# A change to a kernel

A Trainium2 kernel in raw Bass. Each change is traced through the code before it is run; then its result is given, and at the end why.

## The inputs

From the reference program:

~~~python
kernel_name = 'mk_macaron_d1_jaxref_r8_1c9702'
_drawn_inputs = setup_inputs
def setup_inputs(seed: int=0):
    np.random.seed(seed)
    _w = jnp.asarray
    def _L0_attn_setup():
        import jax, jax.numpy as jnp
        import numpy as np
        DIM_Q = 128
        DIM_K = 128
        DIM_V = 128
        OUT_DIM = 128
        B, N = (4, 256)
        def _layer_norm(h, gamma, beta, eps=1e-05):
            mu = jnp.mean(h, axis=-1, keepdims=True)
            var = jnp.mean(jnp.square(h - mu), axis=-1, keepdims=True)
            return (h - mu) * jax.lax.rsqrt(var + eps) * gamma + beta
        key = jax.random.key(seed)
        ks = jax.random.split(key, 8)
        s_in = 1.0 / np.sqrt(DIM_Q)
        s_v = 1.0 / np.sqrt(DIM_V)
        return {'x': jax.random.normal(ks[0], (B, N, DIM_Q), dtype=jnp.float32), 'Wq': jax.random.normal(ks[1], (DIM_Q, DIM_K), dtype=jnp.float32) * s_in, 'Wk': jax.random.normal(ks[2], (DIM_Q, DIM_K), dtype=jnp.float32) * s_in, 'Wv': jax.random.normal(ks[3], (DIM_Q, DIM_V), dtype=jnp.float32) * s_in, 'Wfc': jax.random.normal(ks[4], (DIM_V, OUT_DIM), dtype=jnp.float32) * s_v, 'bfc': jax.random.normal(ks[5], (OUT_DIM,), dtype=jnp.float32) * 0.02, 'gamma': jnp.ones((DIM_V,), dtype=jnp.float32), 'beta': jnp.zeros((DIM_V,), dtype=jnp.float32)}
    _L0_attn_in = _L0_attn_setup()
    def _L0_ffn_setup():
        import jax, jax.numpy as jnp
        import numpy as np
        TOP_K = 2
        EPS = 1e-09
        key = jax.random.key(seed)
        ks = jax.random.split(key, 6)
        B, T, D, H, E = (4, 256, 128, 256, 8)
        x = jax.random.normal(ks[0], (B, T, D), dtype=jnp.float32)
        Wg = jax.random.normal(ks[1], (E, D), dtype=jnp.float32) * 0.02
        W1 = jax.random.normal(ks[2], (E, 2 * H, D), dtype=jnp.float32) * 0.02
        b1 = jax.random.normal(ks[3], (E, 2 * H), dtype=jnp.float32) * 0.02
        Wo = jax.random.normal(ks[4], (D, H), dtype=jnp.float32) * 0.02
        bo = jax.random.normal(ks[5], (D,), dtype=jnp.float32) * 0.02
        return {'x': x, 'Wg': Wg, 'W1': W1, 'b1': b1, 'Wo': Wo, 'bo': bo}
    _L0_ffn_in = _L0_ffn_setup()
    _d = {'L0_attn_x': _L0_attn_in['x'], 'L0_attn_Wq': _L0_attn_in['Wq'], 'L0_attn_Wk': _L0_attn_in['Wk'], 'L0_attn_Wv': _L0_attn_in['Wv'], 'L0_attn_Wfc': _L0_attn_in['Wfc'], 'L0_attn_bfc': _L0_attn_in['bfc'], 'L0_attn_gamma': _L0_attn_in['gamma'], 'L0_attn_beta': _L0_attn_in['beta'], 'L0_ffn_Wg': _L0_ffn_in['Wg'], 'L0_ffn_W1': _L0_ffn_in['W1'], 'L0_ffn_b1': _L0_ffn_in['b1'], 'L0_ffn_Wo': _L0_ffn_in['Wo'], 'L0_ffn_bo': _L0_ffn_in['bo']}
    _x0 = _d['L0_attn_x']
    _d['L0_attn_x'] = jax.random.normal(jax.random.fold_in(jax.random.key(seed), 1), (4, 1024, 128), dtype=_x0.dtype)
    del _x0
    return _d
def setup_inputs(seed=0):
    import zlib
    import numpy as np
    out = dict(_drawn_inputs(seed))
    spreads = {'L0_attn_gamma': (1.0, 0.2), 'L0_attn_beta': (0.0, 0.1)}
    factors = {'L0_attn_bfc': 3.532,
     'L0_ffn_Wg': 3.706,
     'L0_ffn_W1': 3.194,
     'L0_ffn_b1': 8.0,
     'L0_ffn_Wo': 3.161}
    for name, (base, spread) in spreads.items():
        noise = np.random.default_rng([zlib.crc32(name.encode()), seed]).standard_normal(out[name].shape)
        drawn = base * np.exp(spread * noise) if base else spread * noise
        out[name] = jnp.asarray(drawn.astype(out[name].dtype))
    for name, factor in factors.items():
        out[name] = (out[name] * factor).astype(out[name].dtype)
    return out
~~~

## The kernel

This version passes the check below. Parts that the changes do not touch are left out, as marked.

~~~python
from contextlib import ExitStack
import concourse.bass as bass
from concourse import mybir
F32 = mybir.dt.float32
F32R = mybir.dt.float32r
U32 = mybir.dt.uint32
ALU = mybir.AluOpType
ACT = mybir.ActivationFunctionType
AX = mybir.AxisListType
P = 128
LN_EPS = 1e-05
TOPK_EPS = 1e-09
MASKED = -1e30
RING = 4
CREDIT = 1
class Chain:
    def __init__(self, eng, sem):
        self.eng, self.sem, self.base, self.n = eng, sem, 0, 0
    def step(self, ins):
        ins.then_inc(self.sem, 1)
        self.n += 1
    def wait(self):
        self.eng.wait_ge(self.sem, self.base + self.n)
def wait_for(eng, sem, count):
    if not (isinstance(count, int) and count <= 0):
        eng.wait_ge(sem, count)
def pT_count(n):
    return sum(t // 4 + 1 for t in range(max(n, 0)))
def pv_before(g):
    n = 0
    while pT_count(n + 1) <= g:
        n += 1
    return n + 1
SIDE = {(4, 0): ("xT", 0), (5, 0): ("q", 0), (5, 1): ("k", 0), (6, 0): ("xT", 1), (6, 1): ("yT", 0),
        (7, 0): ("v", 0), (7, 1): ("fc", 0), (8, 0): ("q", 1), (8, 2): ("k", 1), (9, 2): ("v", 1),
        (10, 1): ("yT", 1), (11, 1): ("fc", 1)}
PROJECTIONS = [("q", 0), ("k", 0), ("v", 0), ("q", 1), ("k", 1), ("v", 1)]
OWN = ("yT", "fc")
AHEAD = 4
def macaron_kernel(nc, x_in, wq, wk, wv, wfc, bfc, gamma, beta, wg, w1, b1, wo, bo, out):
    B, N, D = x_in.shape
    E, H2, _ = w1.shape
    H = H2 // 2
    HC = H // P
    TILES = B * N // P
    MT = 4
    MACROS = TILES // MT
    BT = N // P
    SCALE = 1.0 / float(D) ** 0.5
# ... lines 50 to 52 left out
    with ExitStack() as ctx:
        def sb(name, shape, dt=F32):
            return ctx.enter_context(nc.sbuf_tensor(name, shape, dt))
        def ps(name, shape):
            return ctx.enter_context(nc.psum_tensor(name, shape, F32))
        def sem(name):
            return ctx.enter_context(nc.semaphore(name))
# ... lines 60 to 95 left out
        b_stats = sb("b_stats", [P, TILES, 6])
# ... lines 97 to 124 left out
        bo_comb = sb("bo_comb", [P, MT, D])
        resid = sb("resid", [P, 2, MT, D])
        q_h = sb("q_h", [P, N], F32R)
        q_l = sb("q_l", [P, N], F32R)
        k_h = sb("k_h", [P, 2 * N], F32R)
        k_l = sb("k_l", [P, 2 * N], F32R)
        v_h = sb("v_h", [P, 2 * BT * D], F32R)
        v_l = sb("v_l", [P, 2 * BT * D], F32R)
        v_f = sb("v_f", [P, 2 * BT * D])
        row_max = sb("row_max", [P, BT])
        neg_max = sb("neg_max", [P, BT])
        row_sum = sb("row_sum", [P, BT])
        row_inv = sb("row_inv", [P, BT])
        probs = w1_rows[:, 0:2 * BT, :].rearrange("p (a t) d -> p a (t d)", a=2)
        pT_h = sb("pT_h", [P, 4, MT * P], F32R)
# ... lines 140 to 154 left out
        ps_y = ps("ps_y", [P, 512])
# ... lines 156 to 165 left out
        S = {n: sem(n) for n in names}
# ... lines 167 to 180 left out
        def pool_rstd(pool, chain, var, eps_out, result, done):
            n = var.shape[1]
            chain.step(pool.tensor_tensor(eps_out, var, ln_eps[:, 0:n], ALU.add))
            chain.wait()
            pool.tensor_tensor(result, eps_out, minus_half[:, 0:n], ALU.pow).then_inc(done, 1)
        def ffn_steps(phase, step, chain, loop):
# ... lines 187 to 205 left out
        def attention_steps(step, chain, loop):
            for n in range(AHEAD):
                step(n + BT, -1, True)
            start = chain.n if chain else 0
            with loop(0, B - 1) as b:
                if chain:
                    per = chain_per_attention[chain.sem.name]
                    chain.base, chain.n = start + b * per, 0
                for n in range(AHEAD, AHEAD + BT):
                    step(n, b, True)
                if chain:
                    assert chain.n == per, (chain.sem.name, chain.n)
            if chain:
                chain.base, chain.n = 0, start + (B - 1) * per
            for n in range(AHEAD, BT):
                step(n, B - 1, False)
        chain_per_loop = {"dve_chain": 2 * 17 + 8, "pool_chain": 8 * 3 + 2 * 2}
        chain_per_attention = {"dve_chain": 8 + 8 + 8, "pool_chain": 2 + 2}
        def at(n, b):
            return (b + 1, n - BT) if n >= BT else (b, n)
        def before_attention(tg, nxt):
            return nxt is None and tg < TILES
        def after_attention(tg):
            return isinstance(tg, int) and tg in (TILES, TILES + 1)
        def begun(b):
            return not (isinstance(b, int) and b < 0)
        def slot(b, size):
            return (b % 2) * size
        def side_unit(n, b, more, place):
            u = SIDE.get((n, place))
            if u and begun(b) and (more or u[0] in OWN):
                return u, (b if u[0] in OWN else b + 1)
            return None
        def part(t, lo, n):
            return t[:, lo:lo + n] if isinstance(lo, int) else t[:, bass.ds(lo, n)]
        @block.gpsimd
        def _(pool):
# ... lines 243 to 259 left out
            def prep(mg):
                pool.wait_ge(S["stat_done"], mg + 1)
                wait_for(pool, S["xn_done"], mg)
                pool.tensor_tensor(var_eps[:, :], mean_var[:, :, 1], ln_eps[:, 0:MT], ALU.add)
                chain.step(pool.tensor_tensor(neg_mean[:, :], mean_var[:, :, 0], minus_one[:, :], ALU.mult))
                chain.wait()
                chain.step(pool.tensor_tensor(rstd[:, :], var_eps[:, :], minus_half[:, 0:MT], ALU.pow))
                chain.wait()
                pool.tensor_tensor(shift[:, :], neg_mean[:, :], rstd[:, :], ALU.mult).then_inc(S["rstd_done"], 1)
            def residual(k, tg, tile):
                pool.wait_ge(S["bo_done"], tg + 1)
                wait_for(pool, S["x_done"], CREDIT + tg - 2)
                xt = x[:, tile:tile + 1, :] if isinstance(tile, int) else x[:, bass.ds(tile, 1), :]
                t = k % MT
                pool.tensor_tensor(resid[:, (k // MT) % 2, t:t + 1, :], xt, bo_comb[:, t:t + 1, :], ALU.add)\
                    .then_inc(S["resid_done"], 1)
            prep(0)
            for c in (0, 2):
                lo, hi = c * 2 * MT, (c + 1) * 2 * MT
                pool.wait_ge(S["last_col"], c + 1)
                pool.tensor_tensor(w1_rows[:, lo:hi, 0:D - 1], w1_rows[:, lo:hi, 0:D - 1],
                                   last_col[:, lo:hi, None].to_broadcast([P, hi - lo, D - 1]),
                                   ALU.subtract).then_inc(S["w1_sub_pool"], 1)
            def batches_rstd(lo, hi, count):
                pool.wait_ge(S["a_stat"], count)
                pool_rstd(pool, chain, b_mean_var[:, lo:hi, 1], b_var_eps[:, lo:hi], b_rstd[:, lo:hi], S["a_rstd"])
            def make_step(phase):
                def step(k, tg, mg, nxt):
                    residual(k, tg, tg - phase * TILES)
                    g = gated[:, k % 2]
                    for e in range(2, E, 2):
                        pool.wait_ge(S["gated_done"], E * tg + e + 2)
                        chain.step(pool.tensor_tensor(g[:, 0:2, :], g[:, 0:2, :], g[:, e:e + 2, :], ALU.add))
                        chain.wait()
                    wait_for(pool, S["gT_done"], CREDIT + tg - 1)
                    pool.tensor_tensor(g_sum[:, k % 2, :], g[:, 0, :], g[:, 1, :], ALU.add)\
                        .then_inc(S["gsum_done"], 1)
                    if k % MT == 0 and nxt is not None:
                        prep(mg + 1)
                    if k == MT and before_attention(tg, nxt):
                        batches_rstd(0, BT, 1)
                return step
            ffn_steps(0, make_step(0), chain, pool.Fori)
            def half_norm(b, j):
# ... lines 304 to 307 left out
                chain.step(pool.tensor_tensor(xn_half[:, j, :, :], rows,
                                              mean[:, :, None].to_broadcast([P, MT, D]), ALU.subtract))
                chain.wait()
                pool.tensor_tensor(xn_half[:, j, :, :], xn_half[:, j, :, :],
                                   inv[:, :, None].to_broadcast([P, MT, D]), ALU.mult).then_inc(S["a_xn"], 1)
            def v_sum(b, j):
                pool.wait_ge(S["pj_lo"], CREDIT + 6 * b + 3 * j + 3)
                pool.wait_ge(S["xa_done"], CREDIT + (2 * b - 2 if not isinstance(b, int) else max(2 * b - 2, 0)))
                lo = slot(b, BT * D) + j * MT * D
                pool.tensor_tensor(part(v_f, lo, MT * D), part(v_h, lo, MT * D).bitcast(F32),
                                   part(v_l, lo, MT * D).bitcast(F32), ALU.add).then_inc(S["vf_done"], 1)
            def add_bfc(b, j):
                wait_for(pool, S["xa_done"], CREDIT + 2 * b + j)
                pool.tensor_tensor(x_bfc[:, :, :], x[:, bass.ds(b * BT + j * MT, MT), :],
                                   bfc_rows[:, None, :].to_broadcast([P, MT, D]), ALU.add)\
                    .then_inc(S["xb_done"], 1)
            def y_rstd_of(b, j):
                pool.wait_ge(S["y_stat"], 2 * b + j + 1)
                wait_for(pool, S["yn_done"], CREDIT + 2 * b + j)
                pool_rstd(pool, chain, y_mean_var[:, :, 1], y_var_eps[:, :], y_rstd[:, :], S["y_rs"])
            def step_a(n, b, more):
                if n == 4 and more:
                    half_norm(b + 1, 0)
                    half_norm(b + 1, 1)
                if n == 4:
                    y_rstd_of(b, 0)
                    if not more:
                        prep(MACROS)
                    add_bfc(b, 0)
                if n == 7 and more:
                    v_sum(b + 1, 0)
                if n == 8 and begun(b):
                    y_rstd_of(b, 1)
                    add_bfc(b, 1)
                if n == 10 and begun(b):
                    v_sum(b + 1, 1)
            v_sum(0, 0)
            v_sum(0, 1)
            batches_rstd(BT, TILES, 2)
            pool.wait_ge(S["a_rstd"], 2)
            pool.wait_ge(S["x_done"], CREDIT + TILES)
            attention_steps(step_a, chain, pool.Fori)
            y_rstd_of(B - 1, 1)
            add_bfc(B - 1, 1)
            ffn_steps(1, make_step(1), chain, pool.Fori)
        @block.scalar
        def _(act):
# ... lines 355 to 366 left out
            def xh(mg, parity):
                act.wait_ge(S["xT_done"], mg + 1)
                if not (isinstance(mg, int) and mg < 2):
                    act.wait_ge(S["h_done"], CREDIT + 4 * E * (mg - 1))
                act.activation(xT_h[:, parity, :], ps_t[:, :], ACT.Copy).then_inc(S["xh_done"], 1)
# ... lines 372 to 381 left out
            def sigmoids(mg):
                act.wait_ge(S["below_done"], mg + 1)
                wait_for(act, S["comb_done"], mg)
                act.activation(sig_pos[:, :, :], below_max[:, :, :], ACT.Sigmoid)
                act.activation(sig_neg[:, :, :], below_max[:, :, :], ACT.Sigmoid, scale=-1.0)\
                    .then_inc(S["sig_done"], 1)
            def bo_part(k, tg, mg):
                if k % MT == 0:
                    act.wait_ge(S["comb_done"], mg + 1)
                wait_for(act, S["resid_done"], CREDIT + tg - 1)
                t = k % MT
                act.activation(bo_comb[:, t, :], bo_rows[:, :], ACT.Copy, scale=comb_sum[:, (k // MT) % 2, t:t + 1])\
                    .then_inc(S["bo_done"], 1)
            def gh(tg):
                act.wait_ge(S["gT_done"], CREDIT + tg + 1)
                wait_for(act, S["y_done"], CREDIT + tg)
                act.activation(gT_h[:, :], ps_g[:, 0:HC * P], ACT.Copy).then_inc(S["gh_done"], 1)
            def step(k, tg, mg, nxt):
                for e in range(E):
                    n = E * tg + e
                    act.wait_ge(S["h_done"], CREDIT + n + 1)
                    wait_for(act, S["gated_done"], n - RING + 1)
                    act.activation(gate[:, e % RING, :], ps_h[:, e % RING, H:2 * H], ACT.Sigmoid)\
                        .then_inc(S["gate_done"], 1)
                    if e == 1:
                        bo_part(k, tg, mg)
                    if e == 6 and k > 0:
                        gh(tg - 1)
                    if nxt is not None:
                        if k % MT == 1 and e > MT:
                            normalise(mg + 1, nxt * MT, e - MT - 1)
                            if e == E - 1:
                                normalise(mg + 1, nxt * MT, MT - 1)
                        if k % MT == 2 and e == 3:
                            xh(mg + 1, (k // MT + 1) % 2)
                        if k % MT == 3 and e == 3:
                            sigmoids(mg + 1)
                    elif before_attention(tg, nxt) and (k, e) in ((6, 4), (7, 3), (7, 6)):
                        first({(6, 4): ("xT", 0), (7, 3): ("q", 0), (7, 6): ("k", 0)}[k, e])
                    if after_attention(tg) and (k, e) == (0, 7):
                        side(("yT", 1), B - 1)
            def side(u, b, bank=ps_t[:, :]):
                what, j = u
                if what == "xT":
                    act.wait_ge(S["a_xT"], 2 * b + j + 1)
                    wait_for(act, S["pj_done"], CREDIT + 6 * b)
                    act.activation(xT_h[:, j, :], bank, ACT.Copy).then_inc(S["a_xh"], 1)
                elif what == "yT":
                    act.wait_ge(S["yT_done"], CREDIT + 2 * b + j + 1)
                    wait_for(act, S["fc_done"], CREDIT + 2 * b + j)
                    act.activation(yT_h[:, :], bank, ACT.Identity, bias=beta_col[:, :], scale=gamma_col[:, :])\
                        .then_inc(S["yh_done"], 1)
                else:
                    u = PROJECTIONS.index((what, j))
                    act.wait_ge(S["pj_done"], CREDIT + 6 * b + u + 1)
                    if what == "q":
                        wait_for(act, S["sc_done"], BT * b - (4 if j == 0 else 0))
                        dst = q_h[:, j * 512:(j + 1) * 512]
                    else:
                        wait_for(act, S["pv_done"], CREDIT + BT * (b - 1))
                        if what == "v":
                            wait_for(act, S["vf_done"], CREDIT + 2 * (b - 1))
                        dst = part(k_h if what == "k" else v_h, slot(b, N) + j * 512, 512)
                    act.activation(dst, bank, ACT.Copy).then_inc(S["pj_hi"], 1)
            def exp_tile(b, i):
                act.wait_ge(S["max_done"], BT * b + i + 1)
                wait_for(act, S["pT_done"], CREDIT + 12 * b + (pT_count(i - 1) if i >= 2 else pT_count(i + 7) - 12))
                wait_for(act, S["yrow_done"], CREDIT + BT * b + (i - BT + 1 if i < AHEAD else 0))
                keys = (i + 1) * P
                s = ps_h[:, 2 * (i % 2):2 * (i % 2) + 2, :].rearrange("p a c -> p (a c)")[:, 0:keys]
                act.activation(probs[:, i % 2, 0:keys], s, ACT.Exp, bias=neg_max[:, i:i + 1], scale=SCALE,
                               accum_out=row_sum[:, i:i + 1]).then_inc(S["exp_done"], 1)
            def pT_high(b, i):
                for c in range(i // 4 + 1):
                    g = pT_count(i) + c
                    w = min(4, i + 1 - 4 * c) * P
                    act.wait_ge(S["pT_done"], CREDIT + 12 * b + g + 1)
                    wait_for(act, S["pv_done"], CREDIT + BT * b + (pv_before(g - 4) if g >= 4 else
                                                                  pv_before(g + 8) - BT))
                    act.activation(pT_h[:, g % 4, 0:w], ps_p[g % 2][:, 0:w], ACT.Copy).then_inc(S["ph_done"], 1)
            def step_a(n, b, more):
                if n + 1 < BT or more:
                    exp_tile(*at(n + 1, b))
                early, *later = (side_unit(n, b, more, place) for place in range(3))
                if early:
                    side(*early)
                pT_high(*at(n, b))
                if n == 5 and not more:
                    for t in range(MT):
                        normalise(MACROS, 0, t)
                for unit in later:
                    if unit and unit[0][0] != "fc":
                        side(*unit)
                if n == 6 and not more:
                    xh(MACROS, 0)
            def first(u):
                if u[0] == "xT":
                    act.wait_ge(S["h_done"], CREDIT + MT * E * (MACROS - 1 + u[1]))
                side(u, 0, first_bank[u])
# ... lines 481 to 514 left out
        def _(pe):
            for name in ("gT_done", "h_done", "y_done", "pj_done", "pv_done", "pT_done", "fc_done", "yT_done"):
                pe.sem_inc(S[name], CREDIT)
            def product(dst, a_h, a_l, b_h, b_l, masked=None):
                pe.matmul(dst, a_h, b_h, start=True, stop=False)
                if masked is not None:
                    pe.matmul(masked, ident_r[:, :], causal_r[:, :], start=False, stop=False)
                pe.matmul(dst, a_h, b_l, start=False, stop=False)
                return pe.matmul(dst, a_l, b_h, start=False, stop=True)
            def transpose_rows(rows, done):
                for t in range(MT):
                    last = pe.transpose(ps_t[:, t * P:(t + 1) * P], rows(t), ident[:, :])
                last.then_inc(done, 1)
            def xT(mg):
                pe.wait_ge(S["xn_done"], mg + 1)
                wait_for(pe, S["xl_done"], mg)
                transpose_rows(lambda t: xn[:, t, :], S["xT_done"])
            def router(mg, parity):
                pe.wait_ge(S["xl_done"], mg + 1)
                wait_for(pe, S["lgc_done"], mg)
                for t in range(MT):
                    x_h, x_l = (rows[:, parity, t * P:(t + 1) * P] for rows in (xT_h, xT_l))
                    lo = 2 * E * t
                    pe.matmul(ps_lg[:, lo:lo + 2 * E], x_h, wg_hl[:, :], start=True, stop=False)
                    last = pe.matmul(ps_lg[:, lo:lo + E], x_l, wg_h, start=False, stop=True)
                last.then_inc(S["lg_done"], 1)
            def gT(k, tg):
                pe.wait_ge(S["gsum_done"], CREDIT + tg + 1)
                wait_for(pe, S["gl_done"], CREDIT + tg)
                for c in range(HC):
                    last = pe.transpose(ps_g[:, c * P:(c + 1) * P], g_sum[:, k % 2, c * P:(c + 1) * P], ident[:, :])
                last.then_inc(S["gT_done"], 1)
# ... lines 547 to 556 left out
            def step(k, tg, mg, nxt):
                for e in range(E):
                    n = E * tg + e
                    wait_for(pe, S["gated_done"], n - RING + 1)
                    if k == 0 and isinstance(tg, int) and tg == 0:
                        pe.wait_ge(S["w_lo"], min(e + RING + 1, E))
                    ts = slice((k % MT) * P, (k % MT + 1) * P)
                    product(ps_h[:, e % RING, :], xT_h[:, (k // MT) % 2, ts], xT_l[:, (k // MT) % 2, ts],
                            w1_h[:, e, :], w1_l[:, e, :]).then_inc(S["h_done"], 1)
                    if e == 2 and k > 1:
                        down(tg - 2)
                    if nxt is not None:
                        if k % MT == 2 and e == 2:
                            xT(mg + 1)
                        if k % MT == 3 and e == 0:
                            router(mg + 1, (k // MT + 1) % 2)
                    if e == 6 and k > 0:
                        gT(k - 1, tg - 1)
                    if before_attention(tg, nxt) and (k, e) in ((6, 1), (6, 6), (7, 2), (7, 5)):
                        first({(6, 1): ("xT", 0), (6, 6): ("xT", 1), (7, 2): ("q", 0), (7, 5): ("k", 0)}[k, e])
                    if after_attention(tg) and (k, e) == (0, 7):
                        bank_free(("yT", 1), B - 1, False)
                        side(("yT", 1), B - 1)
                    if after_attention(tg) and (k, e) == (1, 4):
                        bank_free(("fc", 1), B - 1, False)
                        side(("fc", 1), B - 1)
                if after_attention(tg) and k == 1:
                    read_out(("fc", 1), B - 1)
# ... lines 585 to 594 left out
            def bank_free(u, b, more):
                order = [v for v in SIDE.values() if more or v[0] in OWN]
                if u == ("fc", 0) and not more:
                    pe.wait_ge(S["xl_done"], MACROS + 1)
                elif u == order[0]:
                    read_out(PROJECTIONS[-1], b)
                    wait_for(pe, S["xa_done"], CREDIT + 2 * b)
                else:
                    before = order[order.index(u) - 1]
                    read_out(before, b if before[0] in OWN else b + 1)
            def side(u, b, bank=ps_t[:, :]):
                what, j = u
                if what in ("xT", "yT"):
                    if what == "xT":
                        if isinstance(b, int):
                            pe.wait_ge(S["first_xn"], j + 1)
                        else:
                            pe.wait_ge(S["a_xn"], 2 * b + j - 1)
                        source = xn_half[:, j]
                    else:
                        pe.wait_ge(S["yn_done"], CREDIT + 2 * b + j + 1)
                        source = yn
                    for t in range(MT):
                        last = pe.transpose(bank[:, t * P:(t + 1) * P], source[:, t, :], ident[:, :])
                    last.then_inc(S["a_xT" if what == "xT" else "yT_done"], 1)
                    return
                if what == "fc":
                    pe.wait_ge(S["yl_done"], CREDIT + 2 * b + j + 1)
                    rows_h, rows_l, n, done = yT_h, yT_l, 3, S["fc_done"]
                else:
                    pe.wait_ge(S["a_xl"], 2 * b + j + 1)
                    rows_h, rows_l, n, done = xT_h[:, j, :], xT_l[:, j, :], "qkv".find(what), S["pj_done"]
                if what in ("v", "fc"):
                    for t in range(MT):
                        ts = slice(t * P, (t + 1) * P)
                        last = product(bank[:, ts], rows_h[:, ts], rows_l[:, ts], sq_h[:, n, :], sq_l[:, n, :])
                else:
                    last = product(bank[:, :], sq_h[:, n, :], sq_l[:, n, :], rows_h, rows_l)
                last.then_inc(done, 1)
# ... lines 634 to 653 left out
            def pv(b, i):
                wait_for(pe, S["yrow_done"], CREDIT + BT * b + i)
                pe.wait_ge(S["pj_lo"], CREDIT + 6 * b + (3 if i < MT else 6))
                for kb in range(i + 1):
                    g = pT_count(i) + kb // 4
                    if kb % 4 == 0:
                        pe.wait_ge(S["pl_done"], 12 * b + g + 1)
                    o = (kb % 4) * P
                    a_h, a_l = pT_h[:, g % 4, o:o + P], pT_l[:, g % 4, o:o + P]
                    lo = slot(b, N) + kb * D
                    pe.matmul(ps_y[:, 0:D], a_h, part(v_h, lo, D), start=kb == 0, stop=False)
                    pe.matmul(ps_y[:, 0:D], a_h, part(v_l, lo, D), start=False, stop=False)
                    last = pe.matmul(ps_y[:, 0:D], a_l, part(v_h, lo, D), start=False, stop=kb == i)
                last.then_inc(S["pv_done"], 1)
            def step_a(n, b, more):
                def side_at(place):
                    unit = side_unit(n, b, more, place)
                    if unit:
                        bank_free(unit[0], b, more)
                        side(*unit)
                side_at(0)
                probs_T(*at(n, b))
                if n + 2 < BT or more:
                    scores(*at(n + 2, b))
                side_at(1)
                if (n != BT or begun(b)):
                    pv(*at(n - 1, b))
                side_at(2)
                if n == 6 and not more:
                    read_out(("yT", 0), b)
                    xT(MACROS)
            def first(u):
                if u == ("xT", 0):
                    pe.wait_ge(S["xl_done"], MACROS)
                elif u == ("xT", 1):
                    pe.wait_ge(S["lgc_done"], MACROS)
                elif u == ("q", 0):
                    pe.wait_ge(S["sq_hi"], 3)
                    pe.wait_ge(S["sq_lo"], 1)
                elif u in (("k", 0), ("v", 0)):
                    read_out(PROJECTIONS[PROJECTIONS.index(u) - 1], 0)
                elif u[0] in "qk":
                    pe.wait_ge(S["gated_done"], E * TILES)
                side(u, 0, first_bank[u])
# ... lines 698 to 739 left out
        def _(dve):
            chain = Chain(dve, S["dve_chain"])
            for name in ("gl_done", "x_done", "yrow_done", "xa_done", "yn_done", "pj_lo", "yt_done", "yl_done"):
                dve.sem_inc(S[name], CREDIT)
            def low(dst, src, high, done):
                dve.tensor_tensor(dst, src, high.bitcast(F32), ALU.subtract).then_inc(done, 1)
            def tile_of_x(t, cols=D):
                return x[:, t:t + 1, 0:cols] if isinstance(t, int) else x[:, bass.ds(t, 1), 0:cols]
            def statistics(mg, tile0, t):
                if t < MT:
                    chain.step(dve.bn_stats(stats[:, t, :], tile_of_x(tile0 + t)))
                    return
                chain.wait()
                wait_for(dve, S["rstd_done"], mg)
                dve.tensor_copy(wait_carrier[:, :], stats[:, 0, 0:1])
# ... lines 755 to 765 left out
            def route(part_no, mg, parity):
                if part_no == 1:
                    dve.wait_ge(S["lg_done"], mg + 1)
                    both = ps_lg[:, 0:2 * MT * E].rearrange("p (t h e) -> p t h e", t=MT, h=2)
                    chain.step(dve.tensor_copy(logits[:, :, :], both[:, :, 0, :]))
                    chain.wait()
                    dve.tensor_tensor(logits[:, :, :], logits[:, :, :], both[:, :, 1, :], ALU.add)\
                        .then_inc(S["lgc_done"], 1)
                    dve.wait_ge(S["lgc_done"], mg + 1)
                    dve.tensor_copy(wait_carrier[:, :], logits[:, 0, 0:1])
                    for t in range(MT):
                        ins = dve.max(top8[:, t, :], logits[:, t, :])
                    chain.step(ins)
                elif part_no == 2:
                    wait_for(dve, S["sig_done"], mg)
                    chain.wait()
                    dve.tensor_tensor(below_max[:, :, :], logits[:, :, :], top8[:, :, 0:1].to_broadcast([P, MT, E]),
                                      ALU.subtract).then_inc(S["below_done"], 1)
                    for t in range(MT):
                        ins = dve.max_index(top_at[:, t, :], top8[:, t, :], logits[:, t, :])
                    chain.step(ins)
                elif part_no == 3:
                    chain.wait()
                    chain.step(dve.tensor_tensor(is_first[:, :, :], expert_no[:, :, :],
                                                 top_at[:, :, 0:1].to_broadcast([P, MT, E]), ALU.is_equal))
                    chain.step(dve.tensor_tensor(is_second[:, :, :], expert_no[:, :, :],
                                                 top_at[:, :, 1:2].to_broadcast([P, MT, E]), ALU.is_equal))
                elif part_no == 4:
                    chain.wait()
                    chain.step(dve.tensor_tensor(chosen[:, :, :], is_first[:, :, :], is_second[:, :, :], ALU.add))
                elif part_no == 5:
                    dve.wait_ge(S["sig_done"], mg + 1)
                    chain.step(dve.reciprocal(expo[:, :, :], sig_neg[:, :, :]))
                elif part_no == 6:
                    chain.wait()
                    chain.step(dve.tensor_tensor(exp_all[:, :, :], expo[:, :, :], sig_pos[:, :, :], ALU.mult))
                elif part_no == 7:
                    chain.wait()
                    chain.step(dve.tensor_reduce(z_all[:, :], exp_all[:, :, :], AX.X, ALU.add))
                    chain.step(dve.tensor_tensor(exp_top[:, :, :], exp_all[:, :, :], chosen[:, :, :], ALU.mult))
                elif part_no == 8:
                    chain.wait()
                    chain.step(dve.tensor_reduce(z_top[:, :], exp_top[:, :, :], AX.X, ALU.add))
                elif part_no == 9:
                    chain.wait()
                    chain.step(dve.scalar_tensor_tensor(out=z_den[:, :], in0=z_all[:, :], scalar=TOPK_EPS,
                                                        in1=z_top[:, :], op0=ALU.mult, op1=ALU.add))
                elif part_no == 10:
                    chain.wait()
                    chain.step(dve.reciprocal(z_inv[:, :], z_den[:, :]))
                elif part_no == 11:
                    chain.wait()
                    dve.scalar_tensor_tensor(out=comb[:, parity, :, :], in0=exp_top[:, :, :], scalar=0.5,
                                             in1=z_inv[:, :, None].to_broadcast([P, MT, E]),
                                             op0=ALU.mult, op1=ALU.mult)
                    dve.scalar_tensor_tensor(out=comb_sum[:, parity, :], in0=z_top[:, :], scalar=0.5,
                                             in1=z_inv[:, :], op0=ALU.mult, op1=ALU.mult)\
                        .then_inc(S["comb_done"], 1)
            def g_low(tg):
                dve.wait_ge(S["gh_done"], tg + 1)
                low(gT_l[:, :], ps_g[:, 0:HC * P], gT_h[:, :], S["gl_done"])
            def finish_low(k, tg):
                dve.wait_ge(S["y_done"], CREDIT + tg + 1)
                dve.wait_ge(S["resid_done"], CREDIT + tg + 1)
                rows = resid[:, (k // MT) % 2, k % MT, :]
                chain.step(dve.tensor_tensor(rows, ps_y[:, D:2 * D], rows, ALU.add))
            def finish(k, tile):
                chain.wait()
                dve.tensor_tensor(tile_of_x(tile), ps_y[:, None, 0:D],
                                  resid[:, (k // MT) % 2, k % MT:k % MT + 1, :], ALU.add).then_inc(S["x_done"], 1)
            def finished_statistics(tile):
                dve.wait_ge(S["x_done"], CREDIT + tile + 1)
                dst = b_stats[:, tile:tile + 1, :] if isinstance(tile, int) else b_stats[:, bass.ds(tile, 1), :]
                dve.bn_stats(dst, tile_of_x(tile)).then_inc(S["x_stat"], 1)
            def make_step(phase):
                def step(k, tg, mg, nxt):
                    if k % MT == 0:
                        dve.wait_ge(S["comb_done"], mg + 1)
                    wait_for(dve, S["gsum_done"], CREDIT + tg - 1)
                    for e in range(E):
                        dve.wait_ge(S["gate_done"], E * tg + e + 1)
                        dve.scalar_tensor_tensor(
                            out=gated[:, k % 2, e, :], in0=ps_h[:, e % RING, 0:H],
                            scalar=comb[:, (k // MT) % 2, k % MT, e:e + 1],
                            in1=gate[:, e % RING, :], op0=ALU.mult, op1=ALU.mult).then_inc(S["gated_done"], 1)
                        if nxt is not None:
                            parity = (k // MT + 1) % 2
                            if k % MT == 0 and e <= MT:
                                statistics(mg + 1, nxt * MT, e)
                            if k % MT == 2 and e in (5, 6):
                                x_low(mg + 1, parity, e - 5)
                            if k % MT == 3:
                                for part_no in ((), (1,), (2,), (3,), (4, 5), (6, 7), (8,), (9, 10, 11))[e]:
                                    route(part_no, mg + 1, parity)
                        if e == 6 and k > 0:
                            g_low(tg - 1)
                        if e == 4 and k > 1:
                            finish_low(k - 2, tg - 2)
                        if e == 5 and k > 1:
                            finish(k - 2, tg - 2 - phase * TILES)
                        if e == 7 and k > 1 and phase == 0:
                            finished_statistics(tg - 2)
                        if phase == 0 and k == 0 and e == E - 1:
                            dve.wait_ge(S["sq_hi"], 1)
                            low(sq_l[:, :, :], sq_raw[:, :, :], sq_h[:, :, :], S["sq_lo"])
                        if before_attention(tg, nxt):
                            if (k, e) == (4, 0):
                                mean_variance(0, BT)
                            if (k, e) in ((5, 5), (5, 7), (6, 1), (6, 3)):
                                first_norm({(5, 5): 0, (5, 7): 2, (6, 1): 4, (6, 3): 6}[k, e])
                            if (k, e) in ((6, 6), (7, 4), (7, 7)):
                                first({(6, 6): ("xT", 0), (7, 4): ("q", 0), (7, 7): ("k", 0)}[k, e])
                        if after_attention(tg) and (k, e) == (0, 7):
                            side(("yT", 1), B - 1)
                        if after_attention(tg) and (k, e) == (1, 6):
                            side(("fc", 1), B - 1)
                return step
            def mean_variance(lo, hi):
                dve.wait_ge(S["x_stat"], hi)
                dve.tensor_copy(wait_carrier[:, :], b_stats[:, lo, 0:1])
                for t in range(lo, hi):
                    last = dve.bn_aggr(b_mean_var[:, t, :], b_stats[:, t, :])
                last.then_inc(S["a_stat"], 1)
            def first_norm(t0):
                dve.wait_ge(S["a_rstd"], 1)
                for t in (t0, t0 + 1):
                    ins = dve.tensor_scalar(xn_half[:, t // MT, t % MT, :], x[:, t, :], b_mean_var[:, t, 0:1],
                                            b_rstd[:, t:t + 1], ALU.subtract, ALU.mult)
                if t0 % MT == 2:
                    ins.then_inc(S["first_xn"], 1)
            def first(u):
                side(u, 0, first_bank[u])
            def side(u, b, bank=ps_t[:, :]):
                what, j = u
                if what == "xT":
                    dve.wait_ge(S["a_xh"], 2 * b + j + 1)
                    low(xT_l[:, j, :], bank, xT_h[:, j, :], S["a_xl"])
                elif what == "yT":
                    dve.wait_ge(S["yh_done"], CREDIT + 2 * b + j + 1)
                    wait_for(dve, S["yl_done"], CREDIT + 2 * b + j)
                    dve.tensor_scalar(yT[:, :], bank, gamma_col[:, :], beta_col[:, :], ALU.mult, ALU.add)\
                        .then_inc(S["yt_done"], 1)
                    dve.wait_ge(S["yt_done"], CREDIT + 2 * b + j + 1)
                    low(yT_l[:, :], yT[:, :], yT_h[:, :], S["yl_done"])
                elif what == "fc":
                    finish_x(b, j)
                else:
                    n = PROJECTIONS.index(u)
                    dve.wait_ge(S["pj_hi"], 6 * b + n + 1)
                    if what == "q":
                        hi, lo = (t[:, j * 512:(j + 1) * 512] for t in (q_h, q_l))
                    else:
                        pair = (k_h, k_l) if what == "k" else (v_h, v_l)
                        hi, lo = (part(t, slot(b, N) + j * 512, 512) for t in pair)
                    low(lo, bank, hi, S["pj_lo"])
            def maximum(b, i):
                dve.wait_ge(S["sc_done"], BT * b + i + 1)
                keys = (i + 1) * P
                s = ps_h[:, 2 * (i % 2):2 * (i % 2) + 2, :].rearrange("p a c -> p (a c)")[:, 0:keys]
                chain.step(dve.tensor_reduce(row_max[:, i:i + 1], s, AX.X, ALU.max))
                chain.wait()
                dve.tensor_scalar(neg_max[:, i:i + 1], row_max[:, i:i + 1], -SCALE, None, ALU.mult)\
                    .then_inc(S["max_done"], 1)
            def pT_low(b, i):
                for c in range(i // 4 + 1):
                    g = pT_count(i) + c
                    w = min(4, i + 1 - 4 * c) * P
                    dve.wait_ge(S["ph_done"], 12 * b + g + 1)
                    low(pT_l[:, g % 4, 0:w], ps_p[g % 2][:, 0:w], pT_h[:, g % 4, 0:w], S["pl_done"])
            def rows(b, i):
                dve.wait_ge(S["exp_done"], CREDIT + BT * b + i + 1)
                chain.step(dve.reciprocal(row_inv[:, i:i + 1], row_sum[:, i:i + 1]))
                chain.wait()
                dve.wait_ge(S["pv_done"], CREDIT + BT * b + i + 1)
                dve.wait_ge(S["vf_done"], CREDIT + 2 * b + i // MT + 1)
                dve.scalar_tensor_tensor(out=y[:, i, :], in0=ps_y[:, 0:D], scalar=row_inv[:, i:i + 1],
                                         in1=part(v_f, slot(b, N) + i * D, D), op0=ALU.mult, op1=ALU.add)\
                    .then_inc(S["yrow_done"], 1)
                dve.wait_ge(S["yrow_done"], CREDIT + BT * b + i + 1)
                chain.step(dve.bn_stats(y_stats[:, i % MT, :], y[:, i, :]))
                if i % MT == MT - 1:
                    chain.wait()
                    dve.tensor_copy(wait_carrier[:, :], y_stats[:, 0, 0:1])
                    for t in range(MT):
                        last = dve.bn_aggr(y_mean_var[:, t, :], y_stats[:, t, :])
                    last.then_inc(S["y_stat"], 1)
            def y_norm(b, j):
                dve.wait_ge(S["y_rs"], 2 * b + j + 1)
                wait_for(dve, S["yT_done"], CREDIT + 2 * b + j)
                for t in range(MT):
                    last = dve.tensor_scalar(yn[:, t, :], y[:, j * MT + t, :], y_mean_var[:, t, 0:1],
                                             y_rstd[:, t:t + 1], ALU.subtract, ALU.mult)
                last.then_inc(S["yn_done"], 1)
            def finish_x(b, j):
                dve.wait_ge(S["fc_done"], CREDIT + 2 * b + j + 1)
                dve.wait_ge(S["xb_done"], 2 * b + j + 1)
                dve.tensor_tensor(x[:, bass.ds(b * BT + j * MT, MT), :],
                                  ps_t[:, :].rearrange("p (t d) -> p t d", t=MT), x_bfc[:, :, :], ALU.add)\
                    .then_inc(S["xa_done"], 1)
            def step_a(n, b, more):
                def side_at(place):
                    unit = side_unit(n, b, more, place)
                    if unit:
                        side(*unit)
                side_at(0)
                pT_low(*at(n, b))
                if n + 2 < BT or more:
                    maximum(*at(n + 2, b))
                side_at(1)
                if (n != BT or begun(b)):
                    rows(*at(n - 1, b))
                if n == 5 or n == 9 and begun(b):
                    y_norm(b, (n - 5) // 4)
                side_at(2)
                if not more:
                    if n == 4:
                        for t in range(MT + 1):
                            statistics(MACROS, 0, t)
                    if n == 6:
                        for half in range(2):
                            x_low(MACROS, 0, half)
# ... lines 987 to 1033 left out
            maximum(0, 0)
            finish_low(7, TILES - 1)
            finish(7, TILES - 1)
            maximum(0, 1)
            finished_statistics(TILES - 2)
            finished_statistics(TILES - 1)
            mean_variance(BT, TILES)
            attention_steps(step_a, chain, dve.Fori)
            for part_no in range(1, 5):
                route(part_no, MACROS, 0)
            rows(B - 1, BT - 1)
            for part_no in range(5, 12):
                route(part_no, MACROS, 0)
# ... lines 1047 to 1053 left out
_INS = ["L0_attn_x", "L0_attn_Wq", "L0_attn_Wk", "L0_attn_Wv", "L0_attn_Wfc", "L0_attn_bfc", "L0_attn_gamma",
        "L0_attn_beta", "L0_ffn_Wg", "L0_ffn_W1", "L0_ffn_b1", "L0_ffn_Wo", "L0_ffn_bo"]
def kernel(**inputs):
# ... lines 1057 to 1062 left out
    for name in _INS:
        a = _np.ascontiguousarray(inputs[name])
        arrays[f"in_{name}_dram"] = a
        args.append(nc.dram_tensor(f"in_{name}_dram", a.shape, _mybir.dt.from_np(a.dtype), kind="ExternalInput").ap())
    shape = inputs["L0_attn_x"].shape
    args.append(nc.dram_tensor("out_0_dram", shape, _mybir.dt.float32, kind="ExternalOutput").ap())
# ... lines 1069 to 1072 left out
~~~

## The check

Each version is built for the chip and then run in the instruction-level simulator with its race detector on. The run must end, and the outputs must be finite and agree with the reference within bounds. A version can fail by a data race, a semaphore race, a deadlock, NaN or inf, wrong values, a read of memory that it has not written, or a refusal by the build. The simulator fills memory that was never written with NaN and refuses most reads of bytes that still belong to an earlier tile. The race detector takes semaphore waits and drains, with what follows from them, as order. Queue order serves between TensorE's matmuls and transposes, except in the row-tile case below; on another engine it does not order a compute instruction's write after an earlier compute instruction's read, whatever the distance. It also counts as data races, when nothing orders them, two engines on one PSUM bank and 32-partition quadrant, reads included; two matmuls from different row tiles of one tiling mode into one bank and quadrant; and two Pool instructions in which different Q7 cores both read or both write the same 16 partitions, the cores being counted from each operand's start partition. A wait on an engine's compute instruction covers its earlier compute instructions. Most reads of SBUF or PSUM bytes last written under another tensor's name are refused, padding included.

## Change 1, to the kernel above

~~~diff
--- before.py
+++ after.py
@@ -128,8 +128,7 @@
         q_l = sb("q_l", [P, N], F32R)
         k_h = sb("k_h", [P, 2 * N], F32R)
         k_l = sb("k_l", [P, 2 * N], F32R)
-        v_h = sb("v_h", [P, 2 * BT * D], F32R)
-        v_l = sb("v_l", [P, 2 * BT * D], F32R)
+        v_hl = sb("v_hl", [P, 2 * BT * 2 * D], F32R)
         v_f = sb("v_f", [P, 2 * BT * D])
         row_max = sb("row_max", [P, BT])
         neg_max = sb("neg_max", [P, BT])
@@ -220,7 +219,7 @@
             for n in range(AHEAD, BT):
                 step(n, B - 1, False)
         chain_per_loop = {"dve_chain": 2 * 17 + 8, "pool_chain": 8 * 3 + 2 * 2}
-        chain_per_attention = {"dve_chain": 8 + 8 + 8, "pool_chain": 2 + 2}
+        chain_per_attention = {"dve_chain": 4 * 8, "pool_chain": 2 + 2}
         def at(n, b):
             return (b + 1, n - BT) if n >= BT else (b, n)
         def before_attention(tg, nxt):
@@ -231,6 +230,9 @@
             return not (isinstance(b, int) and b < 0)
         def slot(b, size):
             return (b % 2) * size
+        def v_half(b, j, low):
+            both = part(v_hl, slot(b, BT * 2 * D) + j * MT * 2 * D, MT * 2 * D)
+            return both.rearrange("p (t h d) -> p t h d", t=MT, h=2)[:, :, low, :]
         def side_unit(n, b, more, place):
             u = SIDE.get((n, place))
             if u and begun(b) and (more or u[0] in OWN):
@@ -314,8 +316,9 @@
                 pool.wait_ge(S["pj_lo"], CREDIT + 6 * b + 3 * j + 3)
                 pool.wait_ge(S["xa_done"], CREDIT + (2 * b - 2 if not isinstance(b, int) else max(2 * b - 2, 0)))
                 lo = slot(b, BT * D) + j * MT * D
-                pool.tensor_tensor(part(v_f, lo, MT * D), part(v_h, lo, MT * D).bitcast(F32),
-                                   part(v_l, lo, MT * D).bitcast(F32), ALU.add).then_inc(S["vf_done"], 1)
+                pool.tensor_tensor(part(v_f, lo, MT * D).rearrange("p (t d) -> p t d", t=MT),
+                                   v_half(b, j, 0).bitcast(F32), v_half(b, j, 1).bitcast(F32), ALU.add)\
+                    .then_inc(S["vf_done"], 1)
             def add_bfc(b, j):
                 wait_for(pool, S["xa_done"], CREDIT + 2 * b + j)
                 pool.tensor_tensor(x_bfc[:, :, :], x[:, bass.ds(b * BT + j * MT, MT), :],
@@ -343,7 +346,7 @@
                     v_sum(b + 1, 1)
             v_sum(0, 0)
             v_sum(0, 1)
-            batches_rstd(BT, TILES, 2)
+            batches_rstd(BT, TILES, 4)
             pool.wait_ge(S["a_rstd"], 2)
             pool.wait_ge(S["x_done"], CREDIT + TILES)
             attention_steps(step_a, chain, pool.Fori)
@@ -416,8 +419,8 @@
                             xh(mg + 1, (k // MT + 1) % 2)
                         if k % MT == 3 and e == 3:
                             sigmoids(mg + 1)
-                    elif before_attention(tg, nxt) and (k, e) in ((6, 4), (7, 3), (7, 6)):
-                        first({(6, 4): ("xT", 0), (7, 3): ("q", 0), (7, 6): ("k", 0)}[k, e])
+                    elif before_attention(tg, nxt) and (k, e) in ((6, 4), (7, 2), (7, 5)):
+                        first({(6, 4): ("xT", 0), (7, 2): ("q", 0), (7, 5): ("k", 0)}[k, e])
                     if after_attention(tg) and (k, e) == (0, 7):
                         side(("yT", 1), B - 1)
             def side(u, b, bank=ps_t[:, :]):
@@ -441,7 +444,9 @@
                         wait_for(act, S["pv_done"], CREDIT + BT * (b - 1))
                         if what == "v":
                             wait_for(act, S["vf_done"], CREDIT + 2 * (b - 1))
-                        dst = part(k_h if what == "k" else v_h, slot(b, N) + j * 512, 512)
+                        dst = part(k_h, slot(b, N) + j * 512, 512)
+                        if what == "v":
+                            dst, bank = v_half(b, j, 0), bank.rearrange("p (t d) -> p t d", t=MT)
                     act.activation(dst, bank, ACT.Copy).then_inc(S["pj_hi"], 1)
             def exp_tile(b, i):
                 act.wait_ge(S["max_done"], BT * b + i + 1)
@@ -572,8 +577,8 @@
                             router(mg + 1, (k // MT + 1) % 2)
                     if e == 6 and k > 0:
                         gT(k - 1, tg - 1)
-                    if before_attention(tg, nxt) and (k, e) in ((6, 1), (6, 6), (7, 2), (7, 5)):
-                        first({(6, 1): ("xT", 0), (6, 6): ("xT", 1), (7, 2): ("q", 0), (7, 5): ("k", 0)}[k, e])
+                    if before_attention(tg, nxt) and (k, e) in ((6, 2), (6, 6), (7, 1), (7, 4)):
+                        first({(6, 2): ("xT", 0), (6, 6): ("xT", 1), (7, 1): ("q", 0), (7, 4): ("k", 0)}[k, e])
                     if after_attention(tg) and (k, e) == (0, 7):
                         bank_free(("yT", 1), B - 1, False)
                         side(("yT", 1), B - 1)
@@ -660,10 +665,9 @@
                         pe.wait_ge(S["pl_done"], 12 * b + g + 1)
                     o = (kb % 4) * P
                     a_h, a_l = pT_h[:, g % 4, o:o + P], pT_l[:, g % 4, o:o + P]
-                    lo = slot(b, N) + kb * D
-                    pe.matmul(ps_y[:, 0:D], a_h, part(v_h, lo, D), start=kb == 0, stop=False)
-                    pe.matmul(ps_y[:, 0:D], a_h, part(v_l, lo, D), start=False, stop=False)
-                    last = pe.matmul(ps_y[:, 0:D], a_l, part(v_h, lo, D), start=False, stop=kb == i)
+                    lo = slot(b, BT * 2 * D) + kb * 2 * D
+                    pe.matmul(ps_y[:, 0:2 * D], a_h, part(v_hl, lo, 2 * D), start=kb == 0, stop=False)
+                    last = pe.matmul(ps_y[:, 0:D], a_l, part(v_hl, lo, D), start=False, stop=kb == i)
                 last.then_inc(S["pv_done"], 1)
             def step_a(n, b, more):
                 def side_at(place):
@@ -869,12 +873,12 @@
                             dve.wait_ge(S["sq_hi"], 1)
                             low(sq_l[:, :, :], sq_raw[:, :, :], sq_h[:, :, :], S["sq_lo"])
                         if before_attention(tg, nxt):
-                            if (k, e) == (4, 0):
-                                mean_variance(0, BT)
+                            if (k, e) in ((4, 0), (4, 3), (4, 6)):
+                                mean_variance(8 * (e // 3), 8 * (e // 3) + 8)
                             if (k, e) in ((5, 5), (5, 7), (6, 1), (6, 3)):
                                 first_norm({(5, 5): 0, (5, 7): 2, (6, 1): 4, (6, 3): 6}[k, e])
-                            if (k, e) in ((6, 6), (7, 4), (7, 7)):
-                                first({(6, 6): ("xT", 0), (7, 4): ("q", 0), (7, 7): ("k", 0)}[k, e])
+                            if (k, e) in ((6, 6), (7, 3), (7, 6)):
+                                first({(6, 6): ("xT", 0), (7, 3): ("q", 0), (7, 6): ("k", 0)}[k, e])
                         if after_attention(tg) and (k, e) == (0, 7):
                             side(("yT", 1), B - 1)
                         if after_attention(tg) and (k, e) == (1, 6):
@@ -915,8 +919,10 @@
                     if what == "q":
                         hi, lo = (t[:, j * 512:(j + 1) * 512] for t in (q_h, q_l))
                     else:
-                        pair = (k_h, k_l) if what == "k" else (v_h, v_l)
-                        hi, lo = (part(t, slot(b, N) + j * 512, 512) for t in pair)
+                        hi, lo = (part(t, slot(b, N) + j * 512, 512) for t in (k_h, k_l))
+                        if what == "v":
+                            hi, lo = v_half(b, j, 0), v_half(b, j, 1)
+                            bank = bank.rearrange("p (t d) -> p t d", t=MT)
                     low(lo, bank, hi, S["pj_lo"])
             def maximum(b, i):
                 dve.wait_ge(S["sc_done"], BT * b + i + 1)
@@ -938,9 +944,12 @@
                 chain.wait()
                 dve.wait_ge(S["pv_done"], CREDIT + BT * b + i + 1)
                 dve.wait_ge(S["vf_done"], CREDIT + 2 * b + i // MT + 1)
+                chain.step(dve.scalar_tensor_tensor(
+                    out=y[:, i, :], in0=ps_y[:, D:2 * D], scalar=row_inv[:, i:i + 1],
+                    in1=part(v_f, slot(b, N) + i * D, D), op0=ALU.mult, op1=ALU.add))
+                chain.wait()
                 dve.scalar_tensor_tensor(out=y[:, i, :], in0=ps_y[:, 0:D], scalar=row_inv[:, i:i + 1],
-                                         in1=part(v_f, slot(b, N) + i * D, D), op0=ALU.mult, op1=ALU.add)\
-                    .then_inc(S["yrow_done"], 1)
+                                         in1=y[:, i, :], op0=ALU.mult, op1=ALU.add).then_inc(S["yrow_done"], 1)
                 dve.wait_ge(S["yrow_done"], CREDIT + BT * b + i + 1)
                 chain.step(dve.bn_stats(y_stats[:, i % MT, :], y[:, i, :]))
                 if i % MT == MT - 1:
@@ -1037,7 +1046,7 @@
             maximum(0, 1)
             finished_statistics(TILES - 2)
             finished_statistics(TILES - 1)
-            mean_variance(BT, TILES)
+            mean_variance(3 * BT, TILES)
             attention_steps(step_a, chain, dve.Fori)
             for part_no in range(1, 5):
                 route(part_no, MACROS, 0)
~~~

### Trace

1. Hunks in order, with B=4, N=1024, D=P=128, BT=8, TILES=32, MT=4, MACROS=8, E=8.
 - `v_h` and `v_l` become one `v_hl` [P, 4096] F32R.
 - `chain_per_attention["dve_chain"]` goes from 24 to 32.
 - `v_half(b, j, low)` is a strided view of `v_hl`.
 - Pool `v_sum` reads the two halves and writes `v_f` as 3-D.
 - The late `batches_rstd` waits for `a_stat` 4, formerly 2.
 - ACT: q0 moves to (7,2), k0 to (7,5). `side` writes v through `v_half`.
 - PE: xT0 moves to (6,2), q0 to (7,1), k0 to (7,4).
 - PE `pv`: two matmuls per key block in place of three; `ps_y` columns 0:256.
 - DVE: `mean_variance` at (4,0), (4,3), (4,6); q0 at (7,3), k0 at (7,6).
 - DVE `side` for v uses `v_half`; `rows` gains one instruction; the final `mean_variance` starts at 24.

2. Space and layout. Old: 2 x 2048 x 4 = 16384 bytes per partition. New: 4096 x 4 = 16384, no growth. `slot(b, BT*2*D)` is (b%2)*2048, and j adds 1024. For b=1, j=1 the view starts at 3072 and ends at 4096, the end of the tensor. Tile t of it has high at 256t and low at 256t+128. `pv` uses `lo = slot + kb*2*D`; kb=5 gives 1280, while the writer has j=1, t=1: 1024+256 = 1280. The last block kb=7 gives 1792..2048. Reader and writer agree.

3. Who writes `v_hl` before its first read? ACT writes half 0 and increments `pj_hi`. DVE waits `pj_hi >= 6*b+n+1`, reads half 0 and writes half 1, then increments `pj_lo`. `pv(0,0)` waits `pj_lo >= CREDIT + 3`, and v of j=0 is projection index 2, the third. For i >= 4 the wait is 6, covering v of j=1. Pool's `v_sum` waits `6*b+3*j+3` plus credit, the same points. All bytes of tiles 0 to i are written under the new name.

4. Can the reuse of a slot overtake a reader? ACT for v of batch b waits `pv_done >= CREDIT+8*(b-1)` and `vf_done >= CREDIT + 2*(b-1)` (a wait is skipped when nonpositive). The last user of the slot is batch b-2, whose 8 `pv` and 2 `v_sum` are within those counts. DVE's low write follows ACT through `pj_hi`. The halves interleave, but each j has its own 1024 elements, so a write of j=1 does not meet PE's read of j=0.

5. Are the new operands legal? The bank is viewed as `p (t d)` with t=4, d=128, so ACT and DVE see [P,4,128] on every side. Both take partitions from dim 0 and stay within four dims. The bitcast F32R to F32 keeps the element size. Pool touches only SBUF. In `side` the `k_h` slice built first for v is unused and is replaced; k keeps `k_h`, `k_l`. `first_bank` is in left-out lines, but PE already indexes it as `bank[:, ts]` with 512 columns, which fits the rearrange.

6. `pv` in numbers. The kb=0 matmul with start writes columns 0..255 and clears the bank's bits. By the Trainium skill's page "PSUM — Partial Sum Buffer" a start clears the bits of the 2 KiB bank over the written quadrants and sets those of its output, and later matmuls add where bits are set. `a_l` then adds on 0..127. After i+1 blocks, columns 0..127 hold Ph·Vh + Pl·Vh, and 128..255 hold Ph·Vl: the same three products. Columns 128..255 end with no stop flag; that flag changes nothing on the chip, and `router` has the same shape: 2E columns begun, only E columns stopped, both read by `route`. 256 fp32 is half a bank.

7. Does widening to `ps_y[:, D:2D]` meet another user? In the first FFN phase `finish_low` reads those columns, and `finish` reads 0:D afterwards. PE's first `pv(0,0)` had to be ordered after `finish` already, since both are on one bank and all quadrants; `finish_low` precedes `finish` on DVE through the chain. The next `pv` waits `yrow_done`, now on the second new instruction, hence after both reads.

8. `rows`. The first instruction computes ps_y[D:2D]*inv + v_f into `y`; then `chain.wait()`; the second computes ps_y[0:D]*inv + y. That is algebraically the old result. The read of `y` has its wait, and in-place use has matching element order. Each instruction has one PSUM tensor input. `bn_stats` waits `yrow_done`. Chain steps per batch: 8 from `maximum`, 8 reciprocals, 8 new, 8 `bn_stats` = 32, equal to 4*8, so the assert and the bases hold.

9. `mean_variance`: `8 * (e // 3)` gives ranges 0:8, 8:16, 16:24; the tail gives 24:32. Every tile is covered once. At k=4, tg=28, the tiles finished by (3,7) reach 25, so `x_stat` is 26; the waits for 8, 16, 24 are met. `a_stat` counts 1, 2, 3, then 4. Pool's first rstd waits 1 and reads tiles 0..7, which later calls do not write. The second waits 4 and reads 8..31.

10. The carrier copy writes `wait_carrier` at (4,0), (4,3), (4,6). Is (4,3) ordered after (4,0)? Its wait `x_stat >= 16` is an old count. The gate wait at (4,3) leads back through `gated_done` only to (3,7). No chain step falls between. At (4,6) the chain wait in `finish` at e=5 covers the earlier copies. So one pair of writes on one DVE queue has queue order alone. Nothing reads those bytes. The stated detector rule excludes queue order for a write after an earlier read, and this is a write after a write on a FIFO engine; the Trainium skill's VectorE page says an output hazard makes the next op start after the pipe empties, though it warns that this does not secure read after write. No read is involved, so the pair is no demonstrated race, but it remains the weakest point.

11. Shifted slots: can they deadlock? PE (6,2) xT0 needs `first_xn` 1 from DVE (5,7). ACT (6,4) needs PE (6,2). DVE (6,6) needs ACT (6,4). PE (7,1) q0 needs `a_xl` 1 from DVE (6,6), which also covers both readers of xT0. ACT (7,2), then DVE (7,3), each need the previous one. PE (7,4) k0 calls `read_out` (left out) on q0, done at DVE (7,3), whose h(7,3) PE issued earlier. ACT (7,5) and DVE (7,6) follow. Every dependency goes backward in the schedule.

12. Does ACT's early xT0 copy destroy `xT_h[:, 0]` in use? At k=4..7 the FFN uses parity 1, and macro 6's matmuls are covered by ACT's h waits. That part is unmoved. q0 writes `q_h` with no earlier score to protect.

13. Weighing: layout, counts, accumulation and schedule close. The riskiest new access for values is PE's 256-column read of `v_hl`, closed by `pe.wait_ge(S["pj_lo"], ...)`; the residual doubt is the pair of carrier writes in step 10. A pass is forecast.

Verdict before the run: it passes the check (chance of passing: 79 in 100).

### Result

The version failed with a data race.

~~~text
RaceCondition: Single-core race (core 0)
WRITE(wait_carrier) without proper synchronization with prior op WRITE(wait_carrier) which is DVE instruction #635, but this WRITE is only synchronized with DVE instructions through #632.
Prior Instruction I-6949 : DVE TensorCopy wait:S[x_stat]>=8 out=[dt.float32@wait_carrier_set:[[1, 128], [1, 1]]] in=[dt.float32@b_stats_set:[[192, 128], [1, 1]]] 
Current Instruction I-6965 : DVE TensorCopy wait:S[x_stat]>=16 out=[dt.float32@wait_carrier_set:[[1, 128], [1, 1]]] in=[dt.float32@b_stats_set+48:[[192, 128], [1, 1]]] 
~~~

## Why change 1 failed

Another version passed the same check. Against the failing version:

~~~diff
--- before.py
+++ after.py
@@ -886,7 +886,6 @@
                 return step
             def mean_variance(lo, hi):
                 dve.wait_ge(S["x_stat"], hi)
-                dve.tensor_copy(wait_carrier[:, :], b_stats[:, lo, 0:1])
                 for t in range(lo, hi):
                     last = dve.bn_aggr(b_mean_var[:, t, :], b_stats[:, t, :])
                 last.then_inc(S["a_stat"], 1)
~~~

The message names two carrier copies in `mean_variance`. The edit `if (k, e) in ((4, 0), (4, 3), (4, 6)):` calls it three times. The first two calls are I-6949, with x_stat>=8, and I-6965, with x_stat>=16. Each runs `dve.tensor_copy(wait_carrier[:, :], b_stats[:, lo, 0:1])` into the same [P, 1] bytes.

Between them DVE waits for `gate_done` of experts 1 to 3. ACT's gate for (4,3) waited for `gated_done` only as far as (3,7), and the batch of statistics behind x_stat>=16 is older still. That fits the message: the later write is ordered through #632, while the earlier write is #635. Counting back from the copy, #634 is the gated product of (4,0), #633 the `bn_stats` of (3,7), and #632 the last instruction of `route` part 11, which increments `comb_done`. DVE waits for that count at the start of k=4. This numbering is inferred from the printed code, as the message does not name #632.

The deciding rule comes from the check's text, confirmed by the message: waits and drains, with what follows from them, make order, and between compute instructions queue order serves only TensorE's matmuls and transposes, outside the row-tile case. In the passing kernel (4,0) was the only early call, and later chain and `x_done` waits lay before the next carrier write.

The repair deletes the copy, so the conflicting write is gone. `dve.wait_ge(S["x_stat"], hi)` still stands before every `bn_aggr`, so this is a cure. No printed line reads `wait_carrier`, so whichever write lands last changes no result: only the checker objects.

The trace in hindsight. Step 10 reached the exact pair and then dismissed it. It traced the gate wait back to (3,7), found "one pair of writes on one DVE queue has queue order alone", and closed with "No read is involved, so the pair is no demonstrated race". It assumed that a rule spelled out for a write after an earlier read leaves two writes free.

The check's statement already settled this: semaphore waits and drains count as order, and between compute instructions queue order is granted only between TensorE's matmuls and transposes, outside the row-tile case. By that list a DVE pair with no wait or explicit drain between them is unordered whatever its kinds of access. The appeal to the pipeline's output hazard concerned the chip and not the detector, so it could not close the step.

Step 10 rightly found that (4,6) is covered: `finish_low` takes a chain step at (4,4) and `finish` waits for it at (4,5), after the second copy. Step 13 then gave 79 for a pass while this pair stood open. The counts of steps 8 and 9, 32 chain steps and 26 for `x_stat`, recount correctly.

To carry over. When a helper that writes a fixed scratch operand is called more often or at closer places, look for a semaphore wait or an explicit drain between each two calls that covers the earlier write. For this check, two VectorE writes to the same bytes need a wait or an explicit drain between them even if nothing reads the bytes.
